# A change to a kernel

A Trainium2 kernel in Tile for eight cores. Each change is traced through the code before it is run; then its result is given, and at the end why.

## The inputs

From the reference program:

~~~python
kernel_name = 'mk_flamingo_gated_d1_seqx_r4_757078'
~~~

The reference program's inputs, by name, type and shape, before any split over the cores:

~~~text
x: bfloat16 [8, 256, 256]
ctx_1024: bfloat16 [8, 120, 256]
g_xattn: bfloat16 [1]
g_ffn: bfloat16 [1]
L0_xattn_w_q: bfloat16 [256, 1024]
L0_xattn_w_kv: bfloat16 [256, 2048]
L0_xattn_w_out: bfloat16 [1024, 256]
L0_xattn_b_out: bfloat16 [256]
L0_ffn_W1: bfloat16 [8, 1024, 256]
L0_ffn_W2: bfloat16 [8, 256, 1024]
L0_ffn_Wr: bfloat16 [8, 256]
~~~

## The kernel

This version passes the check below.

~~~python
from concourse import mybir
import concourse.bass as bass
from concourse.masks import make_identity
from contextlib import ExitStack
BF = mybir.dt.bfloat16
F32 = mybir.dt.float32
U32 = mybir.dt.uint32
I32 = mybir.dt.int32
AF = mybir.ActivationFunctionType
ALU = mybir.AluOpType
AX = mybir.AxisListType
C = 96
M = 120
GROUPS = [list(range(8))]
def input_shard_spec():
    c = ("core_a", "core_b", "hbm")
    return {"x": (c, None, None), "ctx_1024": (c, None, None)}
def kernel(tc, ins, outs):
    nc = tc.nc
    out = outs[0]
    x, ctx = ins["x"], ins["ctx_1024"]
    wq, wkv, wo = ins["L0_xattn_w_q"], ins["L0_xattn_w_kv"], ins["L0_xattn_w_out"]
    bo, w1, w2, wr = ins["L0_xattn_b_out"], ins["L0_ffn_W1"], ins["L0_ffn_W2"], ins["L0_ffn_Wr"]
    gx, gf = ins["g_xattn"], ins["g_ffn"]
    V, A, P, T, S = nc.vector, nc.scalar, nc.gpsimd, nc.tensor, nc.sync
    ET = mybir.EngineType
    with tc.sbuf_pool(name="sb", bufs=1) as sb, tc.sbuf_pool(name="wk", bufs=3) as wk, \
            tc.manual_schedule():
        attn_ps = ExitStack()
        ps = attn_ps.enter_context(tc.psum_pool(name="ps", bufs=3))
        pt = attn_ps.enter_context(tc.psum_pool(name="pt", bufs=2))
        def mm(name="mm"):
            return ps.tile([128, 2, 512], F32, name=name, tag="mm")
        def tp(name="tp"):
            return pt.tile([128, 1024], BF, name=name, tag="tp")
        ctx_sb = sb.tile([128, 256], BF, name="ctx_sb")
        x_sb = sb.tile([128, 2, 256], BF, name="x_sb")
        wkv_sb = sb.tile([128, 2, 2048], BF, name="wkv_sb")
        wq_sb = sb.tile([128, 2, 1024], BF, name="wq_sb")
        wo_sb = sb.tile([128, 8, 265], BF, name="wo_sb")
        wot = sb.tile([128, 2, 1024], BF, name="wot")
        g_sb = sb.tile([128, 2], BF, name="g_sb")
        bo_sb = sb.tile([128, 256], BF, name="bo_sb")
        wr_sb = sb.tile([8, 256], BF, name="wr_sb")
        w1t = sb.tile([128, 8, 2, 1024], BF, name="w1t")
        w2t = sb.tile([128, 8, 8, 256], BF, name="w2t")
        wkv_v = wkv[:, :].rearrange("(k p) n -> p k n", p=128)
        wq_v = wq[:, :].rearrange("(k p) n -> p k n", p=128)
        S.dma_start(out=x_sb[:], in_=x[0].rearrange("(p t) d -> p t d", t=2))
        S.dma_start(out=ctx_sb[0:M, :], in_=ctx[0])
        S.dma_start(out=wkv_sb[:, :, 0:512], in_=wkv_v[:, :, 0:512])
        S.dma_start(out=wq_sb[:, :, 0:512], in_=wq_v[:, :, 0:512])
        S.dma_start(out=wkv_sb[:, :, 1024:1536], in_=wkv_v[:, :, 1024:1536])
        S.dma_start(out=wq_sb[:, :, 512:1024], in_=wq_v[:, :, 512:1024])
        S.dma_start(out=wkv_sb[:, :, 512:1024], in_=wkv_v[:, :, 512:1024])
        S.dma_start(out=wkv_sb[:, :, 1536:2048], in_=wkv_v[:, :, 1536:2048])
        S.dma_start(out=wo_sb[:, :, 0:256], in_=wo[:, :].rearrange("(k p) n -> p k n", p=128))
        S.dma_start_transpose(out=wot[:], in_=wo[:, :])
        for e in range(8):
            S.dma_start_transpose(out=w1t[:, e], in_=w1[e])
            S.dma_start_transpose(out=w2t[:, e], in_=w2[e])
        zeros = sb.tile([128, 512], BF, name="zeros")
        V.memset(zeros[:], 0.0)
        def spin(n):
            p = mm("spin")
            for _ in range(n):
                T.matmul(p[:, 0, :], lhsT=zeros[:, 0:128], rhs=zeros[:], start=True, stop=True)
        spin(4)
        warm = sb.tile([128, 1], F32, name="warm")
        A.activation(warm[:], zeros[:, 0:1], AF.Exp)
        A.dma_start(out=wr_sb[:], in_=wr[:, :])
        A.dma_start(out=g_sb[:, 0:1], in_=gx[:].partition_broadcast(128))
        A.dma_start(out=g_sb[:, 1:2], in_=gf[:].partition_broadcast(128))
        A.dma_start(out=bo_sb[:], in_=bo[:].partition_broadcast(128))
        ident = sb.tile([128, 128], BF, name="ident")
        make_identity(nc, ident[:])
        neghalf = sb.tile([128, 2], F32, name="neghalf")
        P.memset(neghalf[:], -0.5)
        mvs, rss = {}, {}
        def ln_stats(src, t, nm):
            mv = mvs.setdefault(nm, sb.tile([128, 2, 2], F32, name=f"mv{nm}") if nm not in mvs else None)
            st = wk.tile([128, 6], F32, name=f"st{nm}")
            V.bn_stats(out=st[:], in_=src[:, t, 0:256])
            V.bn_aggr(out=mv[:, t, :], in_=st[:])
        def ln_rstd(nm, t0, t1):
            if nm not in rss:
                rss[nm] = sb.tile([128, 2], F32, name=f"rs{nm}")
            V.tensor_scalar(out=rss[nm][:, t0:t1], in0=mvs[nm][:, t0:t1, 1], scalar1=1e-5, scalar2=None, op0=ALU.add)
            P.tensor_tensor(out=rss[nm][:, t0:t1], in0=rss[nm][:, t0:t1], in1=neghalf[:, t0:t1], op=ALU.pow)
        def ln_apply(dst, src, nm, t):
            V.tensor_scalar(out=dst[:, t, :], in0=src[:, t, 0:256], scalar1=mvs[nm][:, t, 0:1],
                            scalar2=rss[nm][:, t:t + 1], op0=ALU.subtract, op1=ALU.mult)
        xn = sb.tile([128, 2, 256], BF, name="xn")
        xnt = sb.tile([128, 2, 256], BF, name="xnt")
        ctxt = sb.tile([128, 2, M], BF, name="ctxt")
        p = tp()
        for k in range(2):
            T.transpose(p[:, k * 128:k * 128 + M], ctx_sb[0:M, k * 128:(k + 1) * 128], ident[0:M, 0:M])
        A.copy(ctxt[:], p[:, 0:256].rearrange("p (k m) -> p k m", k=2)[:, :, 0:M])
        spin(1)
        xt = sb.tile([128, 2, 256], BF, name="xt")
        q = tp()
        for t in range(2):
            for k in range(2):
                T.transpose(q[:, k * 256 + t * 128:k * 256 + (t + 1) * 128], x_sb[:, t, k * 128:(k + 1) * 128], ident[:])
        A.copy(xt[:].rearrange("p k n -> p (k n)"), q[:, 0:512])
        spin(3)
        for t in range(2):
            ln_stats(x_sb, t, "a")
        ln_rstd("a", 0, 2)
        for t in range(2):
            ln_apply(xn, x_sb, "a", t)
        def transpose_tok(dst, src, eng_copy):
            q = tp()
            for t in range(2):
                for k in range(2):
                    T.transpose(q[:, k * 256 + t * 128:k * 256 + (t + 1) * 128],
                                src[:, t, k * 128:(k + 1) * 128], ident[:])
            eng_copy(dst[:].rearrange("p k n -> p (k n)"), q[:, 0:512])
        sel = sb.tile([128, 2, M], BF, name="sel")
        P.memset(sel[:], -1.0)
        for b0 in (0, 64):
            P.affine_select(out=sel[b0:b0 + 64], in_=sel[b0:b0 + 64], compare_op=ALU.is_equal, fill=0.0, base=0,
                            pattern=[[1, 2], [0, M]], channel_multiplier=-1)
        mxs = []
        for i in range(2):
            mx = sb.tile([128, 128, 2], BF, name=f"mx{i}")
            P.memset(mx[:], 0.0)
            mxs.append(mx)
        vaug = sb.tile([128, 16, 65], BF, name="vaug")
        P.memset(vaug[:, :, 64:65], 1.0)
        ones = sb.tile([128, 128], BF, name="ones")
        P.memset(ones[:], 1.0)
        ustrict = sb.tile([128, 128], BF, name="ustrict")
        P.affine_select(out=ustrict[:], in_=ones[:], compare_op=ALU.is_gt, fill=0.0, base=0,
                        pattern=[[1, 128]], channel_multiplier=-1)
        iota8 = sb.tile([128, 2, 2, 8], U32, name="iota8")
        P.iota(iota8[:], pattern=[[0, 2], [0, 2], [1, 8]], base=0, channel_multiplier=0)
        iotas = sb.tile([128, 256], BF, name="iotas")
        P.iota(iotas[:], pattern=[[1, 256]], base=-256, channel_multiplier=0,
               allow_small_or_imprecise_dtypes=True)
        kt = sb.tile([128, 8, M], BF, name="kt")
        qt = sb.tile([128, 8, 256], BF, name="qt")
        def proj_k(n, copy):
            p = mm("pk")
            for j in range(4):
                for k in range(2):
                    T.matmul(p[:, 0, j * M:(j + 1) * M], lhsT=wkv_sb[:, k, (n * 4 + j) * 128:(n * 4 + j + 1) * 128],
                             rhs=ctxt[:, k, :], start=(k == 0), stop=(k == 1))
            copy(kt[:, n * 4:(n + 1) * 4, :].rearrange("p j m -> p (j m)"), p[:, 0, 0:4 * M])
        def proj_v(n, copy):
            p = mm("pv")
            for k in range(2):
                T.matmul(p[0:M, 0, :], lhsT=ctxt[:, k, :], rhs=wkv_sb[:, k, 1024 + n * 512:1024 + (n + 1) * 512],
                         start=(k == 0), stop=(k == 1))
            copy(vaug[0:M, n * 8:(n + 1) * 8, 0:64], p[0:M, 0, :].rearrange("p (h d) -> p h d", h=8))
        def proj_q(g, copy):
            p = mm("pq")
            for j in range(2):
                for k in range(2):
                    T.matmul(p[:, 0, j * 256:(j + 1) * 256],
                             lhsT=wq_sb[:, k, (g * 2 + j) * 128:(g * 2 + j + 1) * 128],
                             rhs=xnt[:, k, :], start=(k == 0), stop=(k == 1))
            copy(qt[:, g * 2:(g + 1) * 2, :].rearrange("p j m -> p (j m)"), p[:, 0, :])
        ot = sb.tile([128, 8, 256], BF, name="ot")
        on = sb.tile([128, 2, 1024], BF, name="on")
        mxts, exs, pos_ = {}, {}, {}
        def scores(g):
            p = mm("sc")
            for jj in range(2):
                for t in range(2):
                    for par in range(2):
                        b = par * 64
                        c0 = (jj * 2 + t) * M
                        T.matmul(p[:, par, c0:c0 + M], lhsT=qt[b:b + 64, 2 * g + jj, t * 128:(t + 1) * 128],
                                 rhs=kt[b:b + 64, 2 * g + jj, :], start=True, stop=True)
            mxv = mxs[g % 2][:].rearrange("p (a c) t -> p a (c t)", a=2)
            V.tensor_reduce(out=mxv[:, :, 0:4], in_=p[:, :, 0:4 * M].rearrange("p a (j m) -> p a j m", j=4),
                            axis=AX.X, op=ALU.max)
        def max_t(g):
            q = tp()
            for t in range(2):
                T.transpose(q[:, t * 128:(t + 1) * 128], mxs[g % 2][:, :, t], ident[:])
            mxts[g] = wk.tile([128, 256], BF, name="mxt")
            A.copy(mxts[g][:], q[:, 0:256])
        def probs(g):
            p = mm("st")
            for jj in range(2):
                for par in range(2):
                    b = par * 64
                    T.matmul(p[0:M, par, jj * 256:(jj + 1) * 256], lhsT=kt[b:b + 64, 2 * g + jj, :],
                             rhs=qt[b:b + 64, 2 * g + jj, :], start=True, stop=False)
                for par in range(2):
                    b = par * 64
                    T.matmul(p[0:M, par, jj * 256:(jj + 1) * 256], lhsT=sel[b:b + 64, jj, :],
                             rhs=mxts[g][b:b + 64, :], start=False, stop=True)
            ex = wk.tile([128, 2, 512], BF, name="ex", bufs=3)
            A.activation(ex[0:M], p[0:M], AF.Exp, scale=0.125)
            exs[g] = ex
        def attend(g):
            po = mm("po")
            pos_[g] = po
            for t in range(2):
                for par in range(2):
                    for jj in range(2):
                        hh = jj * 2 + par
                        T.matmul(po[:, t, hh * 65:(hh + 1) * 65],
                                 lhsT=exs[g][0:M, par, jj * 256 + t * 128:jj * 256 + (t + 1) * 128],
                                 rhs=vaug[0:M, g * 4 + hh, :], start=True, stop=True)
            pov = po[:, :, 0:260].rearrange("p t (h d) -> p t h d", h=4)
            rc = wk.tile([128, 2, 4], F32, name="rc")
            V.reciprocal(rc[:], pov[:, :, :, 64])
            V.tensor_tensor(out=on[:, :, g * 256:(g + 1) * 256].rearrange("p t (h d) -> p t h d", h=4),
                            in0=pov[:, :, :, 0:64], in1=rc[:].unsqueeze(3).to_broadcast([128, 2, 4, 64]),
                            op=ALU.mult)
        def o_t(g):
            q = tp()
            for t in range(2):
                for jj in range(2):
                    T.transpose(q[:, jj * 256 + t * 128:jj * 256 + (t + 1) * 128],
                                on[:, t, (g * 2 + jj) * 128:(g * 2 + jj + 1) * 128], ident[:])
            A.copy(ot[:, g * 2:(g + 1) * 2, :].rearrange("p j n -> p (j n)"), q[:, 0:512])
        tg = sb.tile([128, 2], F32, name="tg")
        xb = sb.tile([128, 2, 265], F32, name="xb")
        wrc = sb.tile([8, 256], F32, name="wrc")
        wrs = sb.tile([8, 1], F32, name="wrs")
        wrh = sb.tile([8, 2, 256], BF, name="wrh")
        wrt = sb.tile([128, 4, 9], BF, name="wrt")
        P.memset(wrt[:, 0:2, 8:9], -1.0 / 256)
        P.memset(wrt[:, 2:4, 8:9], 0.0)
        bog = sb.tile([128, 256], F32, name="bog")
        bot = sb.tile([128, 2], BF, name="bot")
        def router_weights():
            V.tensor_reduce(out=wrs[:], in_=wr_sb[:], axis=AX.X, op=ALU.add)
            P.tensor_scalar(out=wrs[:], in0=wrs[:], scalar1=1.0 / 256, scalar2=None, op0=ALU.mult)
            P.tensor_scalar(out=wrc[:], in0=wr_sb[:], scalar1=wrs[:], scalar2=None, op0=ALU.subtract)
            P.tensor_copy(wrh[:, 0, :], wrc[:])
            P.tensor_tensor(out=wrh[:, 1, :], in0=wrc[:], in1=wrh[:, 0, :], op=ALU.subtract)
        def router_weights_t():
            q = tp()
            for s in range(2):
                for k in range(2):
                    T.transpose(q[:, (s * 2 + k) * 8:(s * 2 + k + 1) * 8], wrh[:, s, k * 128:(k + 1) * 128],
                                ident[0:8, 0:8])
            V.tensor_copy(wrt[:, :, 0:8], q[:, 0:32].rearrange("p (k e) -> p k e", k=4))
        def residual():
            A.activation(tg[:], g_sb[:], AF.Tanh)
            P.tensor_scalar(out=bog[:], in0=bo_sb[:], scalar1=tg[:, 0:1], scalar2=None, op0=ALU.mult)
            for t in range(2):
                P.tensor_tensor(out=xb[:, t, 0:256], in0=bog[:], in1=x_sb[:, t, :], op=ALU.add)
        def bias_t():
            q = tp()
            for k in range(2):
                T.transpose(q[:, k * 128:(k + 1) * 128], bo_sb[:, k * 128:(k + 1) * 128], ident[:])
            V.tensor_copy(bot[:], q[:, 0:256].rearrange("p (k n) -> p k n", k=2)[:, :, 0])
        def router_products():
            p = pt.tile([128, 512], F32, name="lx", tag="tp")
            for t in range(2):
                for i in range(4):
                    T.matmul(p[:, t * 9:(t + 1) * 9], lhsT=xt[:, i % 2, t * 128:(t + 1) * 128], rhs=wrt[:, i, :],
                             start=(i == 0), stop=(i == 3))
            for i in range(4):
                T.matmul(p[:, 18:27], lhsT=bot[:, i % 2:i % 2 + 1].to_broadcast([128, 128]), rhs=wrt[:, i, :],
                         start=(i == 0), stop=(i == 3))
            for j in range(8):
                for k in range(2):
                    T.matmul(p[:, 27 + j * 9:36 + j * 9], lhsT=wot[:, k, j * 128:(j + 1) * 128],
                             rhs=wrt[:, k, :], start=(k == 0), stop=(k == 1))
            lx = wk.tile([128, 99], F32, name="lx")
            A.copy(lx[:], p[:, 0:99])
            P.tensor_copy(wo_sb[:, :, 256:265], lx[:, 27:99].rearrange("p (j e) -> p j e", j=8))
            P.tensor_scalar(out=lx[:, 18:27], in0=lx[:, 18:27], scalar1=tg[:, 0:1], scalar2=None, op0=ALU.mult)
            P.tensor_tensor(out=xb[:, :, 256:265], in0=lx[:, 0:18].rearrange("p (t e) -> p t e", t=2),
                            in1=lx[:, 18:27].unsqueeze(1).to_broadcast([128, 2, 9]), op=ALU.add)
        proj_k(0, A.copy)
        transpose_tok(xnt, xn, V.tensor_copy)
        router_weights()
        proj_q(0, A.copy)
        proj_q(1, V.tensor_copy)
        proj_v(0, A.copy)
        bias_t()
        scores(0)
        proj_q(2, A.copy)
        proj_q(3, V.tensor_copy)
        max_t(0)
        proj_k(1, A.copy)
        residual()
        scores(1)
        probs(0)
        router_weights_t()
        proj_v(1, A.copy)
        max_t(1)
        scores(2)
        attend(0)
        probs(1)
        max_t(2)
        scores(3)
        o_t(0)
        attend(1)
        max_t(3)
        probs(2)
        router_products()
        probs(3)
        o_t(1)
        attend(2)
        op = mm("op")
        def out_proj(t, j0, j1):
            for j in range(j0, j1):
                T.matmul(op[:, t, 0:265], lhsT=ot[:, j, t * 128:(t + 1) * 128], rhs=wo_sb[:, j, :],
                         start=(j == 0), stop=(j == 7))
        attend(3)
        out_proj(0, 0, 4)
        o_t(2)
        out_proj(1, 0, 4)
        o_t(3)
        out_proj(0, 4, 8)
        out_proj(1, 4, 8)
        x1 = sb.tile([128, 2, 265], F32, name="x1")
        h = sb.tile([128, 2, 256], BF, name="h")
        m8 = sb.tile([128, 2, 8], F32, name="m8")
        i8 = sb.tile([128, 2, 8], U32, name="i8")
        oh = sb.tile([128, 2, 2, 8], BF, name="oh")
        msk = sb.tile([128, 2, 8], BF, name="msk")
        def residual_add(t):
            V.scalar_tensor_tensor(out=x1[:, t, :], in0=op[:, t, 0:265], scalar=tg[:, 0:1], in1=xb[:, t, :],
                                   op0=ALU.mult, op1=ALU.add)
        spin(5)
        ss = sb.tile([128, 2], F32, name="ss")
        for t in range(2):
            residual_add(t)
            sq = wk.tile([128, 256], BF, name="sq")
            A.activation(sq[:], x1[:, t, 0:256], AF.Square, bias=x1[:, t, 264:265], accum_out=ss[:, t:t + 1])
        A.activation(warm[:], zeros[:, 0:1], AF.Silu)
        for t in range(2):
            V.max(out=m8[:, t, :], in_=x1[:, t, 256:264])
        for t in range(2):
            V.max_index(out=i8[:, t, :], in_max=m8[:, t, :], in_values=x1[:, t, 256:264])
        V.tensor_tensor(out=oh[:], in0=iota8[:], in1=i8[:, :, 0:2].unsqueeze(3).to_broadcast([128, 2, 2, 8]),
                        op=ALU.is_equal)
        rs = sb.tile([128, 2], F32, name="rsb")
        rss["b"] = rs
        V.tensor_scalar(out=rs[:], in0=ss[:], scalar1=1.0 / 256, scalar2=1e-5, op0=ALU.mult, op1=ALU.add)
        P.tensor_tensor(out=rs[:], in0=rs[:], in1=neghalf[:], op=ALU.pow)
        nmr = sb.tile([128, 1], F32, name="nmr")
        P.tensor_tensor(out=nmr[:], in0=x1[:, 1, 264:265], in1=rs[:, 1:2], op=ALU.mult)
        V.tensor_tensor(out=msk[:], in0=oh[:, :, 0, :], in1=oh[:, :, 1, :], op=ALU.add)
        pp = mm("pp")[:, 0, :]
        T.matmul(pp[:, 0:8], lhsT=ustrict[:], rhs=msk[:, 0, :], start=True, stop=True)
        T.matmul(pp[:, 8:16], lhsT=ones[:], rhs=msk[:, 0, :], start=True, stop=False)
        T.matmul(pp[:, 8:16], lhsT=ustrict[:], rhs=msk[:, 1, :], start=False, stop=True)
        T.matmul(pp[:, 16:24], lhsT=ones[:], rhs=msk[:, 0, :], start=True, stop=False)
        T.matmul(pp[:, 16:24], lhsT=ones[:], rhs=msk[:, 1, :], start=False, stop=True)
        pos = sb.tile([128, 2, 8], BF, name="pos")
        V.scalar_tensor_tensor(out=pos[:].rearrange("p t e -> p (t e)"), in0=msk[:].rearrange("p t e -> p (t e)"),
                               scalar=-256.0, in1=pp[:, 0:16], op0=ALU.mult, op1=ALU.add)
        fmax = sb.tile([1, 1], F32, name="fmax")
        V.tensor_reduce(out=fmax[:], in_=pp[0:1, 16:24], axis=AX.X, op=ALU.max)
        A.activation(h[:, 1, :], x1[:, 1, 0:256], AF.Identity, scale=rs[:, 1:2], bias=nmr[:])
        dl = sb.tile([128, 2], F32, name="dl")
        th = sb.tile([128, 2], F32, name="th")
        g2 = sb.tile([128, 2, 2], F32, name="g2")
        gt32 = sb.tile([128, 2, 8], F32, name="gt32")
        gt = sb.tile([128, 2, 8], BF, name="gt")
        flag = sb.tile([1, 1], I32, name="flag")
        def gates():
            V.tensor_tensor(out=dl[:], in0=m8[:, :, 0], in1=m8[:, :, 1], op=ALU.subtract)
            V.tensor_tensor(out=dl[:], in0=dl[:], in1=rss["b"][:], op=ALU.mult)
            A.activation(th[:], dl[:], AF.Tanh, scale=0.5)
            V.tensor_scalar(out=flag[:], in0=fmax[:], scalar1=float(C), scalar2=None, op0=ALU.is_gt)
            V.tensor_scalar(out=g2[:, :, 0], in0=th[:], scalar1=0.5, scalar2=0.5, op0=ALU.mult, op1=ALU.add)
            V.tensor_scalar(out=g2[:, :, 1], in0=th[:], scalar1=-0.5, scalar2=0.5, op0=ALU.mult, op1=ALU.add)
            for t in range(2):
                V.tensor_scalar(out=gt32[:, t, :], in0=oh[:, t, 0, :], scalar1=g2[:, t, 0:1], scalar2=None,
                                op0=ALU.mult)
                V.scalar_tensor_tensor(out=gt[:, t, :], in0=oh[:, t, 1, :], scalar=g2[:, t, 1:2], in1=gt32[:, t, :],
                                       op0=ALU.mult, op1=ALU.add)
        oall0 = sb.tile([128, 8, 256], BF, name="oall0")
        oall1 = sb.tile([128, 8, 256], BF, name="oall1")
        cc_es = ExitStack()
        x2 = sb.tile([128, 2, 256], F32, name="x2")
        x3 = sb.tile([128, 2, 256], BF, name="x3")
        def moe_round(base, W, first):
            io = iotas[:, base:base + W]
            onehs, ogs, xgs, hids, gsels, yss = {}, {}, {}, {}, {}, {}
            cb = pcb.tile([128, 512], F32, name="cb", tag="cb")
            def onehot(g):
                o = wk.tile([128, 2, 2, C], BF, name="oneh", tag="onehot", bufs=4)[:, :, :, 0:W]
                V.tensor_tensor(out=o, in0=io.unsqueeze(1).unsqueeze(1).to_broadcast([128, 2, 2, W]),
                                in1=pos[:, :, 2 * g:2 * g + 2].unsqueeze(3).to_broadcast([128, 2, 2, W]),
                                op=ALU.is_equal)
                onehs[g] = o
            def gather(g, eng_copy):
                p = pm.tile([128, 512], F32, name="pg", tag="mm")
                for dd in range(2):
                    for t in range(2):
                        T.matmul(p[:, dd * 2 * W:(dd + 1) * 2 * W], lhsT=h[:, t, dd * 128:(dd + 1) * 128],
                                 rhs=onehs[g][:, t], start=(t == 0), stop=(t == 1))
                xg = wk.tile([128, 2, 2, C], BF, name="xg", tag="xg", bufs=2)
                eng_copy(xg[:, :, :, 0:W], p[:, 0:4 * W].rearrange("p (k e c) -> p k e c", k=2, e=2))
                xgs[g] = xg
            def ffn1(e):
                p = pf.tile([128, 2, 512], F32, name="f1", tag="f1")
                for f in range(8):
                    for k in range(2):
                        T.matmul(p[:, f // 4, (f % 4) * W:(f % 4 + 1) * W],
                                 lhsT=w1t[:, e, k, f * 128:(f + 1) * 128], rhs=xgs[e // 2][:, k, e % 2, 0:W],
                                 start=(k == 0), stop=(k == 1))
                hid = wk.tile([128, 2, 4 * C], BF, name="hid", tag="hid", bufs=3)[:, :, 0:4 * W]
                A.activation(hid, p[:, :, 0:4 * W], AF.Silu)
                hids[e] = hid
            def gated(g):
                o = wk.tile([128, 2, 2, C], BF, name="og", tag="og", bufs=2)[:, :, :, 0:W]
                V.tensor_tensor(out=o, in0=onehs[g], in1=gt[:, :, 2 * g:2 * g + 2].unsqueeze(3).to_broadcast([128, 2, 2, W]),
                                op=ALU.mult)
                ogs[g] = o
            def scatter_t(g):
                q = pq.tile([128, 1024], BF, name="sq", tag="tp")
                for e in range(2):
                    for t in range(2):
                        T.transpose(q[0:W, (e * 2 + t) * 128:(e * 2 + t + 1) * 128], ogs[g][:, t, e, :], ident[:])
                gsel = wk.tile([128, 512], BF, name="gsel", tag="gsel", bufs=2)
                A.copy(gsel[0:W, :], q[0:W, 0:512])
                gsels[g] = gsel
            def ffn2(e):
                p = pm.tile([128, 512], F32, name="f2", tag="mm")
                for f in range(8):
                    T.matmul(p[0:W, 0:256], lhsT=hids[e][:, f // 4, (f % 4) * W:(f % 4 + 1) * W],
                             rhs=w2t[:, e, f, :], start=(f == 0), stop=(f == 7))
                ys = wk.tile([128, 256], BF, name="ys", tag="ys")
                V.tensor_copy(ys[0:W], p[0:W, 0:256])
                yss[e] = ys
            def combine(e):
                for t in range(2):
                    T.matmul(cb[:, t * 256:(t + 1) * 256],
                             lhsT=gsels[e // 2][0:W, ((e % 2) * 2 + t) * 128:((e % 2) * 2 + t + 1) * 128],
                             rhs=yss[e][0:W, :], start=(e == 0 and t == 0), stop=(e == 7 and t == 1))
            onehot(0)
            if first:
                V.tensor_scalar(out=h[:, 0, :], in0=x1[:, 0, 0:256], scalar1=x1[:, 0, 264:265], scalar2=rs[:, 0:1],
                                op0=ALU.add, op1=ALU.mult)
            gather(0, A.copy)
            onehot(1)
            if first:
                gates()
            for e in range(10):
                if e < 8:
                    ffn1(e)
                    if e % 2 == 0:
                        if e < 6:
                            gather(e // 2 + 1, V.tensor_copy)
                        gated(e // 2)
                        if e < 4:
                            onehot(e // 2 + 2)
                    else:
                        scatter_t(e // 2)
                if 1 <= e < 9:
                    ffn2(e - 1)
                if e >= 2:
                    combine(e - 2)
            if first:
                for t in range(2):
                    V.scalar_tensor_tensor(out=x3[:, t, :], in0=cb[:, t * 256:(t + 1) * 256], scalar=tg[:, 1:2],
                                           in1=x1[:, t, 0:256], op0=ALU.mult, op1=ALU.add)
                A.activation(x2[:].rearrange("p t d -> p (t d)"), cb[:], AF.Copy, scale=1.0)
            else:
                V.tensor_tensor(out=x2[:].rearrange("p t d -> p (t d)"), in0=x2[:].rearrange("p t d -> p (t d)"),
                                in1=cb[:], op=ALU.add)
        attn_ps.close()
        with tc.psum_pool(name="pf", bufs=2) as pf, tc.psum_pool(name="pm", bufs=2) as pm, \
                tc.psum_pool(name="pcb", bufs=1) as pcb, tc.psum_pool(name="pq", bufs=1) as pq:
            moe_round(0, C, True)
            more = nc.values_load(flag[0:1, 0:1], min_val=0, max_val=1)
            with tc.If(more > 0):
                for base in range(C, 256, C):
                    moe_round(base, min(C, 256 - base), False)
                for t in range(2):
                    V.scalar_tensor_tensor(out=x3[:, t, :], in0=x2[:, t, :], scalar=tg[:, 1:2], in1=x1[:, t, 0:256],
                                           op0=ALU.mult, op1=ALU.add)
        halves = [oall0, oall1]
        with tc.collective(replica_groups=GROUPS, shared_outs=[o[:] for o in halves], sems=2) as cc:
            ns = [cc.remote_dma_broadcast_einops(halves[t][:], x3[:, t, :], remote_sem=cc.sems[t],
                                                 repeat="R p f -> S p R f") for t in range(2)]
            for t in range(2):
                cc.wait_inc(cc.sems[t], ns[t], acquire=[halves[t][:]])
        out_v = out[:, :, :].rearrange("r (p t) d -> t p r d", t=2)
        for t in range(2):
            S.dma_start(out=out_v[t], in_=halves[t][:])
~~~

## The check

Each version is built for the chip and then run in the instruction-level simulator with its race detector on. The run must end, and the outputs must be finite and agree with the reference within bounds. A version can fail by a data race, a semaphore race, a deadlock, NaN or inf, wrong values, a read of memory that it has not written, or a refusal by the build. The simulator fills memory that was never written with NaN and refuses most reads of bytes that still belong to an earlier tile. Tile gives a tile its slot at its first write; tiles of one tag take their slots in the order in which the code first writes them, while other ready work may be reordered; a deadlock over slots is found when the kernel is built.

## Change 1, to the kernel above

~~~diff
--- before.py
+++ after.py
@@ -228,6 +228,8 @@
         wrt = sb.tile([128, 4, 9], BF, name="wrt")
         P.memset(wrt[:, 0:2, 8:9], -1.0 / 256)
         P.memset(wrt[:, 2:4, 8:9], 0.0)
+        tgh = sb.tile([128, 1], F32, name="tgh")
+        tghn = sb.tile([128, 1], F32, name="tghn")
         bog = sb.tile([128, 256], F32, name="bog")
         bot = sb.tile([128, 2], BF, name="bot")
         def router_weights():
@@ -245,6 +247,8 @@
             V.tensor_copy(wrt[:, :, 0:8], q[:, 0:32].rearrange("p (k e) -> p k e", k=4))
         def residual():
             A.activation(tg[:], g_sb[:], AF.Tanh)
+            P.tensor_scalar(out=tgh[:], in0=tg[:, 1:2], scalar1=0.5, scalar2=None, op0=ALU.mult)
+            P.tensor_scalar(out=tghn[:], in0=tg[:, 1:2], scalar1=-0.5, scalar2=None, op0=ALU.mult)
             P.tensor_scalar(out=bog[:], in0=bo_sb[:], scalar1=tg[:, 0:1], scalar2=None, op0=ALU.mult)
             for t in range(2):
                 P.tensor_tensor(out=xb[:, t, 0:256], in0=bog[:], in1=x_sb[:, t, :], op=ALU.add)
@@ -343,6 +347,9 @@
         P.tensor_tensor(out=rs[:], in0=rs[:], in1=neghalf[:], op=ALU.pow)
         nmr = sb.tile([128, 1], F32, name="nmr")
         P.tensor_tensor(out=nmr[:], in0=x1[:, 1, 264:265], in1=rs[:, 1:2], op=ALU.mult)
+        x1p = sb.tile([128, 2, 2, 256], BF, name="x1p")
+        P.tensor_copy(x1p[:, 0], x1[:, :, 0:256])
+        P.tensor_tensor(out=x1p[:, 1], in0=x1[:, :, 0:256], in1=x1p[:, 0], op=ALU.subtract)
         V.tensor_tensor(out=msk[:], in0=oh[:, :, 0, :], in1=oh[:, :, 1, :], op=ALU.add)
         pp = mm("pp")[:, 0, :]
         T.matmul(pp[:, 0:8], lhsT=ustrict[:], rhs=msk[:, 0, :], start=True, stop=True)
@@ -367,8 +374,8 @@
             V.tensor_tensor(out=dl[:], in0=dl[:], in1=rss["b"][:], op=ALU.mult)
             A.activation(th[:], dl[:], AF.Tanh, scale=0.5)
             V.tensor_scalar(out=flag[:], in0=fmax[:], scalar1=float(C), scalar2=None, op0=ALU.is_gt)
-            V.tensor_scalar(out=g2[:, :, 0], in0=th[:], scalar1=0.5, scalar2=0.5, op0=ALU.mult, op1=ALU.add)
-            V.tensor_scalar(out=g2[:, :, 1], in0=th[:], scalar1=-0.5, scalar2=0.5, op0=ALU.mult, op1=ALU.add)
+            V.tensor_scalar(out=g2[:, :, 0], in0=th[:], scalar1=tgh[:], scalar2=tgh[:], op0=ALU.mult, op1=ALU.add)
+            V.tensor_scalar(out=g2[:, :, 1], in0=th[:], scalar1=tghn[:], scalar2=tgh[:], op0=ALU.mult, op1=ALU.add)
             for t in range(2):
                 V.tensor_scalar(out=gt32[:, t, :], in0=oh[:, t, 0, :], scalar1=g2[:, t, 0:1], scalar2=None,
                                 op0=ALU.mult)
@@ -377,12 +384,11 @@
         oall0 = sb.tile([128, 8, 256], BF, name="oall0")
         oall1 = sb.tile([128, 8, 256], BF, name="oall1")
         cc_es = ExitStack()
-        x2 = sb.tile([128, 2, 256], F32, name="x2")
         x3 = sb.tile([128, 2, 256], BF, name="x3")
-        def moe_round(base, W, first):
+        def moe_round(base, W, cb):
             io = iotas[:, base:base + W]
             onehs, ogs, xgs, hids, gsels, yss = {}, {}, {}, {}, {}, {}
-            cb = pcb.tile([128, 512], F32, name="cb", tag="cb")
+            first = base == 0
             def onehot(g):
                 o = wk.tile([128, 2, 2, C], BF, name="oneh", tag="onehot", bufs=4)[:, :, :, 0:W]
                 V.tensor_tensor(out=o, in0=io.unsqueeze(1).unsqueeze(1).to_broadcast([128, 2, 2, W]),
@@ -433,7 +439,8 @@
                 for t in range(2):
                     T.matmul(cb[:, t * 256:(t + 1) * 256],
                              lhsT=gsels[e // 2][0:W, ((e % 2) * 2 + t) * 128:((e % 2) * 2 + t + 1) * 128],
-                             rhs=yss[e][0:W, :], start=(e == 0 and t == 0), stop=(e == 7 and t == 1))
+                             rhs=yss[e][0:W, :], start=(first and e == 0 and t == 0),
+                             stop=(first and e == 7 and t == 1))
             onehot(0)
             if first:
                 V.tensor_scalar(out=h[:, 0, :], in0=x1[:, 0, 0:256], scalar1=x1[:, 0, 264:265], scalar2=rs[:, 0:1],
@@ -455,27 +462,23 @@
                         scatter_t(e // 2)
                 if 1 <= e < 9:
                     ffn2(e - 1)
-                if e >= 2:
+                if 2 <= e < 9 or (e == 9 and not first):
                     combine(e - 2)
-            if first:
-                for t in range(2):
-                    V.scalar_tensor_tensor(out=x3[:, t, :], in0=cb[:, t * 256:(t + 1) * 256], scalar=tg[:, 1:2],
-                                           in1=x1[:, t, 0:256], op0=ALU.mult, op1=ALU.add)
-                A.activation(x2[:].rearrange("p t d -> p (t d)"), cb[:], AF.Copy, scale=1.0)
-            else:
-                V.tensor_tensor(out=x2[:].rearrange("p t d -> p (t d)"), in0=x2[:].rearrange("p t d -> p (t d)"),
-                                in1=cb[:], op=ALU.add)
+            return lambda: combine(7)
         attn_ps.close()
         with tc.psum_pool(name="pf", bufs=2) as pf, tc.psum_pool(name="pm", bufs=2) as pm, \
                 tc.psum_pool(name="pcb", bufs=1) as pcb, tc.psum_pool(name="pq", bufs=1) as pq:
-            moe_round(0, C, True)
+            cb = pcb.tile([128, 512], F32, name="cb", tag="cb")
+            last = moe_round(0, C, cb)
             more = nc.values_load(flag[0:1, 0:1], min_val=0, max_val=1)
             with tc.If(more > 0):
                 for base in range(C, 256, C):
-                    moe_round(base, min(C, 256 - base), False)
-                for t in range(2):
-                    V.scalar_tensor_tensor(out=x3[:, t, :], in0=x2[:, t, :], scalar=tg[:, 1:2], in1=x1[:, t, 0:256],
-                                           op0=ALU.mult, op1=ALU.add)
+                    moe_round(base, min(C, 256 - base), cb)
+            for s in range(2):
+                T.matmul(cb[:], lhsT=ident[:], rhs=x1p[:, s].rearrange("p t d -> p (t d)"), start=False, stop=False)
+            last()
+            V.tensor_copy(x3[:, 0, :], cb[:, 0:256])
+            A.copy(x3[:, 1, :], cb[:, 256:512])
         halves = [oall0, oall1]
         with tc.collective(replica_groups=GROUPS, shared_outs=[o[:] for o in halves], sems=2) as cc:
             ns = [cc.remote_dma_broadcast_einops(halves[t][:], x3[:, t, :], remote_sem=cc.sems[t],
~~~

### Trace

1. The diff, hunk by hunk.
 (a) New SBUF tiles `tgh`, `tghn`, each [128,1] F32.
 (b) `residual()` gains two Pool multiplies of `tg[:, 1:2]` by 0.5 and -0.5.
 (c) New tile `x1p` [128,2,2,256] BF, written twice by Pool from `x1`.
 (d) `g2` takes its scalars from `tgh` and `tghn`.
 (e) `x2` is removed. `moe_round` receives `cb`, and `first = base == 0`.
 (f) `combine` sets its start and stop only in the first round.
 (g) Round 0 leaves out `combine(7)` and returns it as a lambda. The x3 and x2 tail is removed.
 (h) One `cb` PSUM tile lives across the If. After it come two identity matmuls, `last()`, and copies of the halves of `cb` into `x3` on V and A.

2. Hunks (a), (b): who writes `tgh`? `P.tensor_scalar(out=tgh[:], in0=tg[:, 1:2], ...)` follows `A.activation(tg[:], g_sb[:], AF.Tanh)`, and column 1 of `g_sb` comes from the `gf` DMA. `residual()` is called before `scores(1)`, and `gates()` reads much later. Pool reads and writes SBUF only, and Tile inserts the cross-engine wait. The two new tiles add a few bytes.

3. Hunk (c): `x1p[:, 0]` is [128,2,256] and matches `x1[:, :, 0:256]`. The copy rounds to BF; the second instruction subtracts that rounded copy and stores the remainder. Does Pool read stale data between the two? Both instructions divide the partitions alike, so a core reads only partitions it wrote itself, and Tile tracks the dependency as well. `x1` columns 0:256 come from `residual_add(t)` for both t before this point, and nothing later rewrites `x1`. The two parts sum to x1 within about 2^-16 relative, and `x3` is BF. Size: 2*2*256*2 = 2048 bytes per partition, exactly what the removed `x2` (2*256*4) used.

4. Hunk (d): old g2 was 0.5*th+0.5 and 0.5-0.5*th. New: th*tgh+tgh = tg1*(0.5*th+0.5), and th*tghn+tgh = tg1*(0.5-0.5*th). Both pointer scalars are F32, so they share a dtype as the Trainium skill's VectorE page requires. The factor tanh(g_ffn) now sits in `gt`, rounded to BF after the product instead of before. That is the same relative error. `gt` feeds `gated`, then `scatter_t`, then `combine`, so `cb` already carries tg1. The output tg1*y + x1 is preserved, provided x1 is added unscaled, as the identity matmul does.

5. Hunk (f): accumulation bits of `cb`, one 2 KiB bank. Round 0, e=0, t=0: start clears the bank and writes columns 0:256. t=1: start False, bits clear, so columns 256:512 are overwritten and set. e=1..6 accumulate. A round with base=96 (W=96) or base=192 (W=64) has start False throughout and accumulates onto set bits. The identity matmuls cover columns 0:512, all set by then: 512 F32 is one bank. `last()` closes over round 0's `first` = True, so its e=7, t=1 matmul carries stop; start is False. Can another group clear those bits? `cb` has pool `pcb` to itself, and live tiles do not share a bank. Bank count: pf 2*2, pm 2, pcb 1, pq 1 = 8.

6. Identity matmul values: `lhsT=ident` (128x128 BF), and rhs `x1p[:, s]` flattened to 512 columns with index t*256+d, matching the columns that `combine` uses for t. The sum is hi+lo = x1. Both instructions run once, whether or not the If is taken. Neither is inside a round, so x1 is not added several times.

7. Hunk (g): trips of the e loop. Round 0: combine(0) at e=2, combine(6) at e=8, e=9 skipped. Later rounds: e=9 runs combine(7). Each expert counts once per round, and `last()` supplies round 0's expert 7.

8. Which tiles does `last()` keep alive across the If? `gsels[3]` and `yss[7]` of round 0. Tag `ys` has three slots. One is held, two remain. At trip e, `ffn2(e-1)` writes ys[e-1] while ys[e-2] is live and ys[e-3] was read by the previous trip's combine. Two suffice.

9. Tag `gsel` has `bufs=2`. One slot is held by round 0's g3, which leaves one for the If. Round base=96: e=1 writes g0. At e=3 the code order is ffn1(3), scatter_t(1), ffn2(2), combine(1). `A.copy(gsel[0:W, :], ...)` for g1 needs g0's slot, which is freed by combine(1), two statements later. Is that a cycle?

 Queues: ACT stops at this copy. PE has ahead of combine(1) the four transposes and ffn2(2). The transposes need `pq`'s one slot, freed by g0's finished copy. ffn2(2) needs hids[2], whose Silu was issued on ACT in trip e=2, before the stuck copy; its `pm` slot is freed by V copies. combine(1) needs gsels[0] and yss[1], both already produced, and does not need g1. So combine(1) can run, g0's slot frees, and the copy proceeds. Trips e=5 and e=7 repeat this with g1/g2 and g2/g3: combine(3) and combine(5) need neither the new gsel nor ACT work behind the blocked copy. At round base=192, g0 follows combine(7) of the earlier round.

 No gsel is read before its own copy, and g3 of round 0 is not overwritten. Slots come from a free pool, so the held slot need not be revisited in rotation. A builder that placed slots strictly in code order across engines under `tc.manual_schedule()` would find no free slot at e=3 and refuse with a deadlock. The stated rule orders only first writes within one tag and lets other ready work go on, so this closes, with residual doubt.

10. The other tags: onehot, og, xg and hid hold nothing for `last()`, since combine reads only gsels and yss. Round 0's other tiles release before or during the If as their readers end.

11. Hunk (h): V reads cb[:, 0:256] and A reads cb[:, 256:512] of one bank. Read against read on one bank and quadrant does collide by the Trainium skill's PSUM page. They are one tile of one tensor, and Tile serializes any same-bank pair of two engines, so the copies run one after the other. Both follow the `last()` matmuls into that bank.

12. `x3` is wholly written by the two copies before `remote_dma_broadcast_einops` reads it, and no write of it remains inside the If. No `x2` name remains in use. `flag` is still written in `gates()` of round 0 before `values_load`.

13. Weighing: the arithmetic, flags, banks and operands close. The riskiest new access is `last()` reading `gsels[3]` past the If while the two-slot gsel tag is reused. It closes because combine(1) needs only g0 and yss[1], so the remaining slot turns over. Forecast: a pass, with a build-time slot deadlock as the chief alternative.

Verdict before the run: it passes the check (chance of passing: 60 in 100).

### Result

The version deadlocked.

~~~text
concourse.bass_interp.DeadlockException: Deadlock detected!
Tile gsel_1023 (needed by I-957, BassTileConditionalBlock from kernel.py::474) is waiting for a slot of tag 'gsel' (without tag= or offset=, a tile's tag is its name) of pool 'wk' (bufs=2); only 1 of that tag's slots is held (by gsel_915), but this control-flow block can't start until as many are free as its body uses.
If the tiles on a line above must be live at the same time, raise bufs= for their tag or give some of them another tag.
Core 0, ins I-1614, InstMatmult from kernel.py::478 deadlocked waiting for instruction I-1612, InstMatmult from kernel.py::440 to start in instruction I-1614
Core 0, ins I-1614, InstMatmult from kernel.py::478 deadlocked waiting for instruction I-957, BassTileConditionalBlock from kernel.py::474 to start in instruction I-1614
Core 0, ins I-1614, InstMatmult from kernel.py::478 deadlocked waiting for instruction I-1613, InstMatmult from kernel.py::440 to start in instruction I-1614
Core 0, ins I-1615, InstMatmult from kernel.py::478 deadlocked waiting for instruction I-1614, InstMatmult from kernel.py::478 to start in instruction I-1615
Core 0, ins I-1616, InstMatmult from kernel.py::440 deadlocked waiting for instruction I-1612, InstMatmult from kernel.py::440 to start in instruction I-1616
Core 0, ins I-1616, InstMatmult from kernel.py::440 deadlocked waiting for instruction I-1613, InstMatmult from kernel.py::440 to start in instruction I-1616
Core 0, ins I-1616, InstMatmult from kernel.py::440 deadlocked waiting for instruction I-1615, InstMatmult from kernel.py::478 to start in instruction I-1616
Core 0, ins I-1617, InstMatmult from kernel.py::440 deadlocked waiting for instruction I-1616, InstMatmult from /opt
~~~

## Trying a fix

The message says that `gsel_1023`, first needed by the conditional block I-957 at line 474, lacks a slot: tag `gsel` has `bufs=2`, `gsel_915` holds one, and the block starts only with as many free as its body uses. Round 0 writes four `gsel` tiles; the change postpones `combine(7)` to `last()`, so `gsels[3]`, likely `gsel_915`, stays live past `tc.If`. The body uses two slots, one is free, and the release stands after the block. I-1614 and I-1615, the matmuls at 478, queue behind it, as does I-1616 at 440; the tail is cut. `yss[7]` is held likewise in three-slot tag `ys`. This repair keeps both tiles outside the body's tags. Separate tags do so whatever count the body uses; a larger `bufs` might let the body use more.

~~~diff
--- before.py
+++ after.py
@@ -425,5 +425,5 @@
                     for t in range(2):
                         T.transpose(q[0:W, (e * 2 + t) * 128:(e * 2 + t + 1) * 128], ogs[g][:, t, e, :], ident[:])
-                gsel = wk.tile([128, 512], BF, name="gsel", tag="gsel", bufs=2)
+                gsel = wk.tile([128, 512], BF, name="gsel", tag="gsel_last" if first and g == 3 else "gsel", bufs=2)
                 A.copy(gsel[0:W, :], q[0:W, 0:512])
                 gsels[g] = gsel
@@ -433,5 +433,5 @@
                     T.matmul(p[0:W, 0:256], lhsT=hids[e][:, f // 4, (f % 4) * W:(f % 4 + 1) * W],
                              rhs=w2t[:, e, f, :], start=(f == 0), stop=(f == 7))
-                ys = wk.tile([128, 256], BF, name="ys", tag="ys")
+                ys = wk.tile([128, 256], BF, name="ys", tag="ys_last" if first and e == 7 else "ys")
                 V.tensor_copy(ys[0:W], p[0:W, 0:256])
                 yss[e] = ys
~~~

Every `gsel` and `ys` slot is released by matmuls before the block, so the body finds two and three free, and `last()` reads tiles in tags that the body never touches. The new tags add 2 * 1024 + 3 * 512 = 3584 bytes per partition, well within the space. What remains is a fault that the deadlock hid, such as accumulation into `cb` across the block; its flags and columns recount correctly, so a pass is likely. Chance of passing: 88 in 100.

The patched version passed the check.

The run confirms that the block starts once both tiles read by `last()` are outside the body's `gsel` and `ys` slots; the patched version was not run on a chip. The patch cures the fault for the check and keeps the deferred `combine(7)`. It gives up 3584 bytes per partition, of which 1536 are ever written. The `ys` hunk was not tested alone, so its need is unproven.

## Why change 1 failed

The deciding rule comes from the message: the block "can't start until as many are free as its body uses". The body uses two slots of `gsel`, and 2 - 1 = 1 is free. In the first kernel `if e >= 2:` ran `combine(7)` at e=9 of round 0, before the If, so no `gsel` or `ys` slot was held across it.

On a chip. The build stops while the instructions are being ordered, so no program exists and nothing reaches a chip.

The trace in hindsight. Step 9 went wrong. It reached the right tag and the right holder, "One slot is held by round 0's g3", then asked whether the rounds inside the If could turn over on the one slot left. Its order for e=3 is right, but it takes for granted that the block may start with one slot free. It treated the body as ordinary instructions whose slots are taken one by one.

The entry to `with tc.If(more > 0):` was never checked. The printed code shows what to count: `bufs=2`, four `scatter_t` calls per round inside the block, and `last()` after it.

Step 8 has the same gap: "Two suffice" counts turnover of `ys` inside the rounds, while the body, with eight `ffn2` calls per round, likely counts all three slots. No run tested that tag alone; the patched version moves `yss[7]` out of it as well. Step 10's "before or during the If" rests on the same assumption: a slot that the body counts on must be free before the block starts.

Step 13 named a slot deadlock as the alternative, but its ground for the pass, "the remaining slot turns over", says nothing about the block's start.

To carry over. When a change moves the last reader of a tile from before a `tc.If` to after it, count for each tag the slots held across the block by tiles that its body does not use plus those its body uses, and compare the sum with `bufs`. Turnover inside the body does not help, because the block needs its slots free before it starts.
